# A change to a kernel

A Trainium2 kernel in raw Bass. Each change is traced through the code before it is run; then its result is given, and at the end why.

## The inputs

From the reference program:

~~~python
kernel_name = 'mk_conv_seq_d2_conv_nchw512_610ad9'
~~~

The reference program's inputs, by name, type and shape:

~~~text
x: float32 [8, 512, 32, 32]
L0_conv_norm_w: float32 [512]
L0_conv_norm_b: float32 [512]
L0_conv_qkv_w: float32 [1536, 512]
L0_conv_proj_w: float32 [512, 512]
L0_conv_proj_b: float32 [512]
L1_conv_Wq: float32 [64, 512]
L1_conv_bq: float32 [64]
L1_conv_Wv: float32 [512, 512]
L1_conv_bv: float32 [512]
L1_conv_gamma: float32 [1]
~~~

## The kernel

This version passes the check below. Parts that the changes do not touch are left out, as marked.

~~~python
from contextlib import ExitStack
import numpy as np
import concourse.bass as bass
from concourse import mybir
B, C, N = 8, 512, 1024
P = 128
KT = C // P
ST = N // P
QT = ST // 2
HEADS = 8
D = C // HEADS
HALF = 512
NH = N // HALF
GROUPS = 32
EPS = 1e-5
SCALE = float(D) ** -0.5
F32 = mybir.dt.float32
F32R = mybir.dt.float32r
ALU = mybir.AluOpType
ACT = mybir.ActivationFunctionType
AX_X = mybir.AxisListType.X
S = ("s0", "s1")
MISC = ("m0", "m1")
LAST = HEADS - 1
TILES = HEADS * ST + NH * ST
# ... lines 26 to 33 stand in the diff
    ("g", 0), ("v1", 0), ("g", 1), ("v1", 1),
    ("v1a", 2), ("max", HEADS, 0), ("v1b", 2), ("max", HEADS, 1), ("v1a", 3), ("max", HEADS, 2), ("v1b", 3),
    ("max", HEADS, 3), ("v1a", 4), ("max", HEADS, 4), ("v1b", 4), ("v1a", 5), ("max", HEADS, 5), ("v1b", 5), ("max", HEADS, 6),
    ("v1a", 6), ("max", HEADS, 7), ("v1b", 6), ("v1a", 7), ("s1",), ("v1b", 7),
)
STATS_AT = {0: (0, 1, 2), 1: (3, 4, 5), 2: (6, 7)}
MEAN_AT, VAR_AT = 3, 4
NORM_Y = {5: (0,), 6: (1, 2), 9: (3,)}
NORM_HI = {6: (0,), 7: (1,), 9: (2,), 10: (3,)}
NORM_LO = {9: (0,), 11: (1,), 12: (2,), 13: (3,)}
RESIDUAL_AT = {1: (0, 1), 2: (2, 3)}
DENOMINATORS_AT = ST + 1
INVERT1_AT = ST + 2
OUTPUT_AT = {ST + 3: 0, ST + 4: 1, ST + 5: 2, ST + 6: 3}
OUT_ORDER = (2, 3, 0, 1)
FIRST_PIECES = 4
PIECES = tuple(
# ... lines 51 to 60 left out
def unit_of(i):
    h, j = divmod(i, ST)
    if h + 2 < HEADS and j < 7:
        return ("qk", h + 2, 0, j + 1) if j < KT - 1 else ("qk", h + 2, 1, j - KT + 1)
    if h + 3 < HEADS:
        return ("qk", h + 3, 0, 0)
# ... lines 67 to 81 left out
OUT_PAIRS = ("m0", "m1", "s0", "s1")
def place(what):
    kind = what[0]
    if kind in ("v", "v1"):
        return S[what[1] % 2]
    if kind == "s":
        return S[what[2] % 2]
    if kind == "qk":
        return MISC[what[2]] if what[1] < 2 else "m0"
    if kind == "g":
        return MISC[what[1]]
    return {"pv": "acc", "proj": "m0", "den": "s1"}.get(kind) or OUT_PAIRS[what[1]]
def psum_uses():
    uses = {n: [] for n in (*S, "acc", *MISC)}
    def add(what):
        if what[0] == "max":
            for pair, w in max_uses(what[1], what[2]):
                uses[pair].append(w)
# ... lines 100 to 107 stand in the diff
    for h in range(HEADS):
        for j in range(ST):
            if max_of(h, j):
                add(("max", *max_of(h, j)))
            if h * ST + j + 1 < HEADS * ST:
                add(("s", *divmod(h * ST + j + 1, ST)))
            unit = unit_of(h * ST + j)
            if unit and unit[3] == 0:
                add(unit[:3])
    for n in range(NH):
        for m in range(KT):
            add(("out", m, n))
    for what in LAYER1:
        if what[0] not in ("v1b", "s1"):
            add(("v1", what[1]) if what[0] == "v1a" else what)
    for n in range(NH):
        add(("den", n))
# ... lines 125 to 139 left out
def filling(im, what, pair=None):
# ... lines 141 to 143 left out
def use(im, what, pair=None, done=0):
# ... lines 145 to 150 left out
def attention_kernel(nc, x, wqk, wv, wv1, wp, wq1, pb, norm_w, norm_b, bv1, bq1, gamma, group, out):
    with ExitStack() as ctx:
        def sb(name, shape, dt=F32):
            return ctx.enter_context(nc.sbuf_tensor(name, shape, dt))
        def sem(name):
            return ctx.enter_context(nc.semaphore(name))
# ... lines 157 to 161 left out
        with ExitStack() as shared:
# ... lines 163 to 167 left out
            ql_f = shared.enter_context(nc.sbuf_tensor("ql_f", [P, N], F32))
# ... lines 169 to 175 left out
        x_mid = sb("x_mid", [P, KT, N])
# ... lines 177 to 206 left out
        bank = {n: ctx.enter_context(nc.psum_tensor(f"ps_{n}", [P, N], F32)) for n in ("s0", "s1", "acc", "misc")}
        filled = {n: sem(f"{n}_filled") for n in USES}
        drained = {n: sem(f"{n}_drained") for n in USES}
        wqk_in, wv_in, w2_in = sem("wqk_in"), sem("wv_in"), sem("w2_in")
        w_hi, w_split, w2_hi, w2_split = sem("w_hi"), sem("w_split"), sem("w2_hi"), sem("w2_split")
        wqk_out, wv_out, w2_out = sem("wqk_out"), sem("wv_out"), sem("w2_out")
        consts_in, ones_set, x_loaded, mid_loaded = sem("consts_in"), sem("ones_set"), sem("x_loaded"), sem("mid_loaded")
        stat_ready, grp_filled, mean_taken = sem("stat_ready"), sem("grp_filled"), sem("mean_taken")
        var_ready, rstd_ready, y_ready = sem("var_ready"), sem("rstd_ready"), sem("y_ready")
        norm_hi, norm_lo = sem("norm_hi"), sem("norm_lo")
        g_hi, max_ready, row_back = sem("g_hi"), sem("max_ready"), [sem(f"row_back{n}") for n in range(NH)]
        tail_scaled, tail_hi, tail_lo, tail_end_lo = (
            sem(n) for n in ("tail_scaled", "tail_hi", "tail_lo", "tail_end_lo")
        )
        v_hi, mid_hi, mid_lo = sem("v_hi"), sem("mid_hi"), sem("mid_lo")
        wqk_loaded = [sem(f"wqk_loaded{i}") for i in range(2)]
        wv_loaded, wp_loaded, wp_kept, wp1_read = sem("wv_loaded"), sem("wp_loaded"), sem("wp_kept"), sem("wp1_read")
        qk_hi, k_high_in, k_low_in, q_twin = sem("qk_hi"), sem("k_high_in"), sem("k_low_in"), sem("q_twin")
        qk_twin = [sem(f"qk_twin{i}") for i in range(2)]
        e_hi, e_full, hi_done, pv_done = sem("e_hi"), sem("e_full"), sem("hi_done"), sem("pv_done")
        a_taken, b_filled, b_taken, b_added = sem("a_taken"), sem("b_filled"), sem("b_taken"), sem("b_added")
        e_added, add_hi, add_lo = sem("e_added"), sem("add_hi"), sem("add_lo")
        moved = [sem(f"moved{i}") for i in range(3)]
        wp2_loaded, wp2_read = sem("wp2_loaded"), sem("wp2_read")
        h_added, h_scaled, h_hi, h_lo, h_in = (sem(n) for n in ("h_added", "h_scaled", "h_hi", "h_lo", "h_in"))
# ... lines 232 to 238 stand in the diff
            return slice(n * HALF, (n + 1) * HALF)
        def rows_of(h):
            return slice(D * (h % 2), D * (h % 2) + D)
        def misc(pair):
            return bank["misc"][:, half(MISC.index(pair))]
        def out_bank(m, n):
            pair = OUT_PAIRS[m]
            return misc(pair) if pair in MISC else bank[pair][:, half(n)]
        def v_start(j, h):
            return j * VT + h * VB
        def head_high_v(h, j):
            return v_all[:, v_start(j, h) : v_start(j, h) + P]
        def head_low_v(h, j):
            start = v_start(j, h) + D
            return v_all[:, start : start + (P if h == LAST else D + 2)]
        def last_v_low(j):
            return v_all[:, v_start(j, LAST) : v_start(j, LAST) + D]
# ... lines 256 to 266 left out
        def heads_v(part, j):
            start = j * VT + part * D
            return v_all[:, start : start + HEADS * VB].rearrange("p (h c) -> p h c", h=HEADS)[:, :, 0:D]
        def v1_part(part, j, m):
            start = v_start(j, m if part else KT + m)
            return v_all[:, start : start + P]
        def all_v1(part, j):
            start = v_start(j, 0 if part else KT)
# ... lines 275 to 283 left out
        e_sum = [ql_f[:, half(n)] for n in range(NH)]
# ... lines 285 to 289 left out
        w2_raw = [x_mid[:, i, :] for i in range(KT)]
# ... lines 291 to 294 left out
        def _(sp):
            sp.sem_inc(out_done, 16)
# ... lines 297 to 305 left out
            sp.dma_start(x_mid[:, 0:2, :].rearrange("p k n -> p (k n)"), wv1).then_inc(w2_in, 16)
            sp.dma_start(x_mid[:, 2:4, :].rearrange("p k n -> p (k n)"), wp).then_inc(w2_in, 16)
            sp.dma_start(wq1_raw, wq1).then_inc(w2_in, 16)
            sp.wait_ge(w_split, 1)
            for h in range(2):
                for part in range(2):
                    sp.dma_start(
                        w_qk[h][:, part].rearrange("p k n -> p (k n)").bitcast(F32),
                        wqk_parts[part][:, h * KT * P : (h + 1) * KT * P].bitcast(F32),
                    ).then_inc(wqk_loaded[h], 16)
            sp.wait_ge(w_split, KT)
            for part in range(2):
                sp.dma_start(
                    qk_hl[0:HEADS, :, part, :].rearrange("h p n -> p h n"),
                    wqk_parts[part].rearrange("p (h n) -> p h n", h=HEADS).bitcast(F32),
# ... lines 321 to 326 left out
            def load_wp(p):
                sp.dma_start(w_p[p].bitcast(F32), p_hl[p]).then_inc(wp_loaded, 16)
            def load_wv(src):
                for part in range(2):
                    sp.dma_start(
                        w_v[:, part].rearrange("p k n -> p (k n)").bitcast(F32), src[:, part]
                    ).then_inc(wv_loaded, 16)
            def load_wv1(part):
                high, low = v1_hl[:, 0], v1_hl[:, 1].rearrange("p (k n) -> p k n", k=KT)
                if part == 0:
                    sp.dma_start(w_v[:, 0].rearrange("p k n -> p (k n)").bitcast(F32), high).then_inc(wv_loaded, 16)
                k = slice(part * KT // 2, (part + 1) * KT // 2)
                sp.dma_start(w_v[:, 1, k, :].bitcast(F32), low[:, k, :]).then_inc(wv_loaded, 16)
            def wait_filled(im, what):
                sp.wait_ge(filled[pair_of(what)], filling(im, what))
# ... lines 342 to 347 left out
            def move_low(im, h, n):
                s, c, done = slot_of(h), half(n), im * HEADS * NH + h * NH + n
                wait_drained(im, ("qk", h, n))
# ... lines 351 to 410 left out
                rows = rden_row[h % 2 : h % 2 + 1, :]
                sp.wait_ge(rden_out, 16 * (done + 1))
                for i in (1, 2):
                    sp.wait_ge(moved[i], 16 * (done + 1))
                for n in range(NH):
                    sp.dma_start(
                        inverse[n * D : (n + 1) * D, :], rows[:, half(n)].to_broadcast([D, HALF])
                    ).then_inc(rden_back, 16)
            def place_head(b, h):
                done = b * LAST + h
                sp.wait_ge(h_hi, done + 1)
                sp.wait_ge(h_lo, done + 1)
                if done:
                    sp.wait_ge(h_in, 16 * 2 * NH * done)
                for tile, part in ((hh, head_high), (hl, head_low)):
                    for n in range(NH):
                        sp.dma_start(
# ... lines 428 to 433 stand in the diff
                    max_row(b, h, 1)
                    if h:
# ... lines 436 to 456 stand in the diff
                    if h + 4 <= HEADS:
                        load_wqk(h + 4)
                    if h == 5:
                        wait_filled(b, ("qk", LAST, 1))
                        sp.dma_start(w_p[2].bitcast(F32), p_hl[2]).then_inc(wp2_loaded, 16)
                    if h == 5 and next_x is not None:
# ... lines 463 to 471 stand in the diff
                    if h == LAST:
                        place_head(b, LAST - 1)
                        load_wv1(0)
                        sp.wait_ge(wp1_read, b + 1)
                        load_wv1(1)
                if next_x is not None:
                    wait_filled(b, ("out", KT - 1, 1))
                    sp.dma_start(x_in[:], next_x).then_inc(x_loaded, 16)
                    wait_filled(b, ("g", 1))
                    load_wqk(0)
                for n in range(NH):
                    max_row(b, HEADS, n)
                if next_x is not None:
                    wait_filled(b, ("v1", ST - 1))
                    load_wv(v_hl)
                for n in range(NH):
                    sp.wait_ge(out_ready, b * NH + n + 1)
                    sp.dma_start(image_out[:, :, half(n)], x_mid[:, :, half(n)]).then_inc(out_done, 16)
            def store_piece(i):
                sp.wait_ge(w2_split, i + 1)
                for part, tile in enumerate((w2_high[i].bitcast(F32), w2_raw[i])):
                    if i < KT // 2:
                        dst = v1_hl[:, part, i * N : (i + 1) * N]
                    else:
                        t = NH * (i - KT // 2)
                        dst = p_hl[t : t + NH, :, part, :].rearrange("t p n -> p t n")
# ... lines 498 to 506 left out
            for part, tile in enumerate((wq1_high.bitcast(F32), wq1_raw)):
                sp.dma_start(qk_hl[HEADS, :, part, :], tile).then_inc(w2_out, 16)
# ... lines 509 to 519 left out
            sp.wait_ge(out_done, 16 + B * NH * 16)
        @program.gpsimd
        def _(pool):
# ... lines 523 to 541 left out
            def image(b, last):
# ... lines 543 to 547 left out
                def add_tile(h, j):
                    pool.wait_ge(e_hi, b * TILES + h * ST + j + 1)
                    e, total = eh[j % 2], sum_of(j // QT)
                    if j % QT == 0:
                        added(nc.gpsimd.tensor_tensor(total, e[:, half(0)].bitcast(F32), e[:, half(1)].bitcast(F32), ALU.add))
                    else:
                        for a in range(2):
                            added(nc.gpsimd.tensor_tensor(total, total, e[:, half(a)].bitcast(F32), ALU.add))
# ... lines 556 to 561 left out
                def merge_head(h):
# ... lines 563 to 565 left out
                    nc.gpsimd.tensor_tensor(hf[:, c], ha[:, half(0)], ha_other[:], ALU.add).then_inc(h_added, 1)
                    pool.wait_ge(h_added, done + 1)
                    pool.wait_ge(b_taken, b * UNITS + NH * (h + 1))
                    nc.gpsimd.tensor_tensor(hf[:, c], hf[:, c], hb[:], ALU.add).then_inc(b_added, 1)
# ... lines 570 to 614 left out
                for n in range(NH):
                    for i, m in enumerate(OUT_ORDER):
# ... lines 617 to 621 left out
                        x_part = x_mid[:, m, half(n)]
                        added = nc.gpsimd.tensor_tensor(x_part, outs[m], x_part, ALU.add)
# ... lines 624 to 627 left out
        def _(act):
            act.sem_inc(t1_drained, 1)
            act.wait_ge(wqk_in, 16)
            for i in range(KT):
                c = slice(i * N, (i + 1) * N)
                nc.scalar.activation(wqk_high[:, c], wqk_raw[:, c], ACT.Copy).then_inc(w_hi, 1)
# ... lines 634 to 637 left out
            def wait_filled(im, what, pair=None):
                act.wait_ge(filled[pair or pair_of(what)], filling(im, what, pair))
            def split_v(im, j, layer):
                wait_filled(im, (("v", "v1")[layer], j))
                ps = bank[S[j % 2]][:, 0:C]
# ... lines 643 to 646 left out
                nc.scalar.activation(dst, ps, ACT.Copy).then_inc(v_hi, 1)
            def split_qk(im, h, n):
                wait_filled(im, ("qk", h, n))
                nc.scalar.activation(q_hh[slot_of(h)][:, half(n)], misc(pair_of(("qk", h, n))), ACT.Copy).then_inc(qk_hi, 1)
            def exp_high(b, i, src, width, scale):
                act.wait_ge(hi_done, 1 + b * TILES + max(i - 1, 0))
                if i > 1:
                    act.wait_ge(e_added, b * ADD_STEPS + steps_before(i - 1))
                nc.scalar.activation(eh[i % 2][:, 0:width], src, ACT.Exp, scale=scale).then_inc(e_hi, 1)
            def exp_full(src, scale):
                nc.scalar.activation(src, src, ACT.Exp, scale=scale).then_inc(e_full, 1)
            def head_exp_high(im, i):
                wait_filled(im, ("s", *divmod(i, ST)))
                exp_high(im, i, bank[S[i % 2]][:], N, SCALE)
            def head_exp_full(i):
                exp_full(bank[S[i % 2]][:], SCALE)
            def prologue(im, steps):
# ... lines 664 to 670 stand in the diff
                    act.wait_ge(wv_out, 16)
                head_exp_high(im, 0)
                head_exp_full(0)
            for k in range(KT):
                norm_hi_part(0, k)
            act.wait_ge(wv_in, 16)
            nc.scalar.activation(w_v[:, 0], wv_f[:, 1], ACT.Copy).then_inc(w_hi, 1)
            act.wait_ge(w2_in, 3 * 16)
            for raw, high in (*zip(w2_raw, w2_high), (wq1_raw, wq1_high)):
                nc.scalar.activation(high, raw, ACT.Copy).then_inc(w2_hi, 1)
            act.wait_ge(wqk_out, 2 * 16)
            prologue(0, FIRST_PROLOGUE)
            def image(b, last):
                def high_sum(h, n):
                    unit = b * UNITS + NH * h + n
                    act.wait_ge(e_added, b * ADD_STEPS + steps_before(h * ST + (n + 1) * QT))
                    act.wait_ge(b_filled, unit)
                    nc.scalar.activation(e_high[:], sum_of(n), ACT.Copy).then_inc(add_hi, 1)
                def copy_a(h, n):
# ... lines 690 to 694 left out
                    nc.scalar.activation(ha[:, half(n)], bank["acc"][:, half(0)], ACT.Copy).then_inc(a_taken, 1)
                def copy_b(h, n):
                    act.wait_ge(b_filled, b * UNITS + NH * h + n + 1)
                    ps = bank["acc"][:, half(1)]
                    if n == 0:
                        if b or h:
                            act.wait_ge(b_added, b * LAST + h)
                        nc.scalar.activation(hb[0 : D + 1, :], ps[0 : D + 1, :], ACT.Copy).then_inc(b_taken, 1)
                    else:
                        act.wait_ge(den_spread[0], 16 * (b * LAST + h + 1))
                        nc.scalar.activation(hb[D:P, :], ps[0:D, :], ACT.Copy)
                        nc.scalar.activation(den_row(h), ps[D : D + 1, :], ACT.Copy).then_inc(b_taken, 1)
                def head_hi(h):
                    done = b * LAST + h
                    act.wait_ge(h_scaled, done + 1)
                    if done:
                        act.wait_ge(h_in, 16 * 2 * NH * done)
                    nc.scalar.activation(head_high[:], hf[:, half(0)], ACT.Copy).then_inc(h_hi, 1)
                def tail_hi_piece(i):
                    if i < len(PIECES) - 1:
                        act.wait_ge(tail_scaled, b * (len(PIECES) - 1) + i + 1)
                    else:
                        act.wait_ge(drained["acc"], use(b, ("pv",), done=1))
                    r = rows_of(LAST)
                    nc.scalar.activation(hh[3][r, tail_queries(i)], hf[r, tail_columns(i)], ACT.Copy).then_inc(tail_hi, 1)
                for h in range(HEADS):
                    for j in range(ST):
                        i = h * ST + j
                        split = {2: (h + 2, 0), 6: (h + 2, 1)}.get(j) if h + 2 < HEADS else None
                        if i + 1 < HEADS * ST:
                            head_exp_high(b, i + 1)
                            head_exp_full(i + 1)
                        if h < LAST and j % QT == QT - 1:
                            copy_a(h, j // QT)
                            high_sum(h, j // QT)
                        if split:
                            split_qk(b, *split)
                        if h and j == 0:
# ... lines 733 to 742 stand in the diff
                    nc.scalar.activation(xh[:, m, half(n)], x_mid[:, m, half(n)], ACT.Copy).then_inc(mid_hi, 1)
                tail_hi_piece(FIRST_PIECES - 1)
                tail_hi_piece(FIRST_PIECES)
                mid_hi_part(0, 0)
                mid_hi_part(1, 0)
                tail_hi_piece(FIRST_PIECES + 1)
                for m in range(2, KT):
                    mid_hi_part(m, 0)
                for m in range(KT):
                    mid_hi_part(m, 1)
                def split_g(n):
                    wait_filled(b, ("g", n))
                    for dst, r in ((q_hh[0], slice(0, P)), (k_h1[0], slice(0, D)), (k_hl[0], slice(0, D))):
                        last_part = nc.scalar.activation(
                            dst[r, half(n)], misc(MISC[n])[r, :], ACT.Identity, bias=bq_c[r, :]
                        )
                    last_part.then_inc(g_hi, 1)
                def exp1_high(i):
                    act.wait_ge(t1_filled, b * NH * ST + i + 1)
                    exp_high(b, HEADS * ST + i, bank["s0"][:, half(i % 2)], HALF, 1.0)
                for what in LAYER1:
                    if what[0] == "g":
                        split_g(what[1])
                    if what[0] in ("v1", "v1b"):
                        split_v(b, what[1], 1)
                    if what[0] == "s1":
                        exp1_high(0)
                def copy_outputs():
# ... lines 771 to 777 stand in the diff
                    nc.scalar.activation(hf[:, half(0)], bank["s1"][:, half(0)], ACT.Copy).then_inc(drained["s1"], 1)
# ... lines 779 to 784 stand in the diff
                        nc.scalar.activation(
                            x_mid[:, k, :], x_mid[:, k, :], ACT.Identity, bias=gb_c[:, k : k + 1]
                        ).then_inc(residual, 1)
                    if i == ST:
                        copy_outputs()
                        sum_high_part(0)
                    if not last:
                        for k in NORM_HI.get(i, ()):
                            norm_hi_part(b + 1, k)
                sum_high_part(1)
                copy_denominators()
            for b in range(B):
                image(b, b == B - 1)
                if b + 1 < B:
                    prologue(b + 1, PROLOGUE)
        @program.vector
        def _(dve):
            for n in drained:
# ... lines 803 to 825 left out
            def group_mean(im, link):
                dve.wait_ge(stat_ready, im * 2 + 1)
                dve.wait_ge(grp_filled, im * 2 + 1)
                nc.vector.tensor_copy(mean_c, bank["s1"][:, HALF : HALF + KT]).then_inc(mean_taken, 1)
# ... lines 830 to 832 left out
                nc.vector.tensor_tensor(dev_c, dev_c, mv[:, :, 1], ALU.add).then_inc(stat_ready, 1)
            def group_variance(im, link):
                dve.wait_ge(grp_filled, im * 2 + 2)
                nc.vector.tensor_scalar(var_c, bank["s1"][:, HALF : HALF + KT], EPS, None, ALU.add).then_inc(var_ready, 1)
# ... lines 837 to 843 left out
            def norm_lo_part(im, k):
                dve.wait_ge(norm_hi, im * KT + k + 1)
                nc.vector.scalar_tensor_tensor(
                    out=xl[:, k, :], in0=x_in[:, k, :], scalar=nb_c[:, k : k + 1],
                    in1=xh[:, k, :].bitcast(F32), op0=ALU.add, op1=ALU.subtract,
                ).then_inc(norm_lo, 1)
            def wait_filled(im, what, pair=None):
                dve.wait_ge(filled[pair or pair_of(what)], filling(im, what, pair))
            def drain(ins, what, pair=None):
                ins.then_inc(drained[pair or pair_of(what)], 1)
            def split_v_lo(im, j, layer):
                dve.wait_ge(v_hi, im * 2 * ST + layer * ST + j + 1)
                ps = bank[S[j % 2]][:, 0:C]
# ... lines 857 to 862 left out
            def lo_qk(im, h, n):
                s, c, ps = slot_of(h), half(n), misc(pair_of(("qk", h, n)))
                dve.wait_ge(qk_hi, im * HEADS * NH + h * NH + n + 1)
                drain(nc.vector.tensor_tensor(q_lm[s][:, c], ps, q_hh[s][:, c].bitcast(F32), ALU.subtract), ("qk", h, n))
            def row_max(im, h, t, only=None):
                for n, (pair, what) in enumerate(max_uses(h, t)):
                    if only not in (None, n):
                        continue
                    wait_filled(im, what)
                    if pair == "acc":
                        ps = bank["acc"][:].rearrange("p (a n) -> p a n", a=NH)
                        drain(nc.vector.reduce_max(mx_half[h % 2][:, t, :], ps, AX_X), what)
                    else:
                        drain(nc.vector.reduce_max(mx_half[h % 2][:, t, n : n + 1], misc(pair), AX_X), what)
            def full_max(im, h, n):
                for t in (n * QT + QT - 2, n * QT + QT - 1):
                    pair, what = max_uses(h, t)[-1]
                    dve.wait_ge(drained[pair], use(im, what, done=1))
                tiles = slice(n * QT, (n + 1) * QT)
                nc.vector.reduce_max(mx[h % 2][:, tiles], mx_half[h % 2][:, tiles, :], AX_X).then_inc(max_ready, 1)
            def prologue(im, steps):
# ... lines 884 to 890 stand in the diff
                        if what[2] == QT - 1:
                            full_max(im, 0, 0)
            dve.wait_ge(x_loaded, 16)
            for i in range(KT * NH):
                last_stats = statistics(i)
            channel_moments(first_link, last_stats)
            group_mean(0, first_link)
            group_variance(0, first_link)
            for k in range(KT):
                norm_y(k)
            for k in range(KT):
                norm_lo_part(0, k)
            dve.wait_ge(w_hi, KT + 1)
            nc.vector.tensor_tensor(w_v[:, 1], wv_f[:, 1], w_v[:, 0].bitcast(F32), ALU.subtract).then_inc(w_split, 1)
            assert first_links[0] == START_LINKS, first_links
            prologue(0, FIRST_PROLOGUE)
            def image(b, last):
# ... lines 908 to 910 left out
                    steps[0] += 1
                    dve.wait_ge(dve_step, b * DVE_LINKS + START_LINKS + steps[0])
                def exp_lo(i, emptied, src, width):
                    dve.wait_ge(e_full, b * TILES + i + 1)
                    dve.wait_ge(pv_done, 1 + b * TILES + max(i - 1, 0))
                    nc.vector.tensor_tensor(
                        el[i % 2][:, 0:width], src, eh[i % 2][:, 0:width].bitcast(F32), ALU.subtract
                    ).then_inc(emptied, 1)
                def head_exp_lo(h, j, a):
                    i, c = h * ST + j, half(a)
                    if a == 0:
                        dve.wait_ge(e_full, b * TILES + i + 1)
                        dve.wait_ge(pv_done, 1 + b * TILES + max(i - 1, 0))
                    low = nc.vector.tensor_tensor(el[i % 2][:, c], bank[S[j % 2]][:, c], eh[i % 2][:, c].bitcast(F32), ALU.subtract)
                    if a:
                        low.then_inc(drained[S[j % 2]], 1)
                def add_proj(m, n):
# ... lines 928 to 934 stand in the diff
                            out=x_part, in0=misc("m0"), scalar=pb_c[:, m : m + 1], in1=x_part, op0=ALU.add, op1=ALU.add
                        ),
                        what,
                    )
                def invert_denominators(h):
                    for n in range(NH):
                        dve.wait_ge(den_spread[n], 16 * (b * LAST + h + 1))
                    nc.vector.reciprocal(rden_c[:], den_c[:]).then_inc(rden_ready, 1)
                def normalise_piece(i):
                    n, piece = PIECES[i]
                    r, c = rows_of(LAST), tail_columns(i)
                    ps = bank["acc"][:, half(n)]
                    if i == 0:
                        dve.wait_ge(add_lo, (b + 1) * UNITS)
                    if i == FIRST_PIECES:
                        dve.wait_ge(h_lo, (b + 1) * LAST)
                    link(nc.vector.reciprocal(hf[r, c], ps[D:P, piece]))
# ... lines 952 to 954 left out
                for h in range(HEADS):
                    for j in range(ST):
# ... lines 957 to 965 left out
                        if work and work[:4:3] == ("qk", KT - 1):
# ... lines 967 to 978 left out
                def add_out(m, n):
                    what = ("out", m, n)
                    wait_filled(b, what)
                    x_part = x_mid[:, m, half(n)]
                    if (m, n) in WHOLE:
                        added = nc.vector.scalar_tensor_tensor(
                            out=x_part, in0=out_bank(m, n), scalar=pb_c[:, m : m + 1], in1=x_part, op0=ALU.add, op1=ALU.add
                        )
                    else:
                        added = nc.vector.tensor_tensor(x_part, out_bank(m, n), x_part, ALU.add)
                    drain(added, what)
                def mid_lo_part(m, n):
# ... lines 991 to 993 left out
                    nc.vector.tensor_tensor(
                        xl[:, m, half(n)], x_mid[:, m, half(n)], xh[:, m, half(n)].bitcast(F32), ALU.subtract
# ... lines 996 to 1009 left out
                def lo_g(n):
                    dve.wait_ge(g_hi, b * NH + n + 1)
                    for dst, r in ((q_lm[0], slice(0, D)), (k_hl[0], slice(D, P))):
                        low = nc.vector.scalar_tensor_tensor(
                            out=dst[r, half(n)], in0=misc(MISC[n])[r, :], scalar=bq_c[r, :],
                            in1=q_hh[0][r, half(n)].bitcast(F32), op0=ALU.add, op1=ALU.subtract,
# ... lines 1016 to 1018 left out
                    if what[0] == "g":
                        lo_g(what[1])
                    if what[0] in ("v1", "v1b"):
                        split_v_lo(b, what[1], 1)
                    if what[0] == "max":
                        row_max(b, *what[1:])
                        if what[2] % QT == QT - 1:
                            full_max(b, HEADS, what[2] // QT)
                def out_of(m):
                    return bank[("acc", "misc")[m // 2]][:, half(m % 2)]
                den = bank["s1"][:, half(0)]
                def scale_output(n, m):
                    src = out_of(m) if n else outs[m]
                    return nc.vector.scalar_tensor_tensor(
                        out=outs[m], in0=src, scalar=gamma_c, in1=hf[:, half(1)], op0=ALU.mult, op1=ALU.mult
                    )
                def add_exponentials(i):
# ... lines 1036 to 1045 stand in the diff
                    nc.vector.tensor_tensor(
                        sum_low[n], e_sum[n], sum_high[n].bitcast(F32), ALU.subtract
                    ).then_inc(sum_lo, 1)
                for i in range(NH * ST):
                    if i == ST:
                        for pair in MISC:
                            wait_filled(b, ("o", 0), pair)
                            drain(nc.vector.tensor_copy(hl_f[:, half(MISC.index(pair))], misc(pair)), ("o", 0), pair)
                    add_exponentials(i)
                    exp_lo(HEADS * ST + i, t1_drained, bank["s0"][:, half(i % 2)], HALF)
                    if i == ST:
                        sum_low_part(0)
                    if i == INVERT1_AT:
                        wait_filled(b, ("den", 0))
                        drain(nc.vector.reciprocal(hf[:, half(1)], den), ("den", 0))
                        dve.wait_ge(drained["s1"], use(b, ("den", 0), done=1))
                        for pair in MISC:
# ... lines 1063 to 1066 left out
                    if not last:
                        if i == min(STATS_AT):
                            dve.wait_ge(x_loaded, (b + 2) * 16)
                        for k in STATS_AT.get(i, ()):
# ... lines 1071 to 1077 left out
                        for k in NORM_Y.get(i, ()):
                            norm_y(k)
                        for k in NORM_LO.get(i, ()):
# ... lines 1081 to 1100 left out
        def _(pe):
# ... lines 1102 to 1105 left out
            def group_average(im, which, values):
                pe.wait_ge(stat_ready, im * 2 + which + 1)
                nc.tensor.matmul(bank["s1"][:, HALF : HALF + KT], grp[:], values, start=True, stop=True).then_inc(
# ... lines 1109 to 1121 left out
            def project_v(im, j, layer, ks=range(KT)):
# ... lines 1123 to 1128 left out
                for k in ks:
                    last = product(
                        bank[S[j % 2]][:, 0:C], (xh[:, k, t], xl[:, k, t]), (w_v[:, 0, k, :], w_v[:, 1, k, :]),
# ... lines 1132 to 1135 left out
            def qk_part(im, h, n, k):
                what = ("qk", h, n)
                w = w_qk[h % 2]
                if k == 0:
                    wait_free(im, what)
                    if n == 0:
                        pe.wait_ge(wqk_loaded[h % 2], 16 * (im * (HEADS // 2 + (h + 1) % 2) + h // 2 + 2))
                last = product(
                    misc(place(what)), (w[:, 0, k, :], w[:, 1, k, :]), (xh[:, k, half(n)], xl[:, k, half(n)]),
                    k == 0, k == KT - 1,
                )
                if k == KT - 1:
                    fill(last, what)
            def max_part(im, h, t, only=None):
                s = slot_of(h)
                uses = max_uses(h, t)
                for n in range(NH):
# ... lines 1153 to 1165 left out
                    ps = bank["acc"][:, half(n)] if pair == "acc" else misc(pair)
# ... lines 1167 to 1179 left out
            def head_scores(im, h, j):
                what = ("s", h, j)
                wait_free(im, what)
                if j % QT == 0:
                    pe.wait_ge(row_back[j // QT], 16 * (im * (HEADS + 1) + h + 1))
                if j == 0:
                    pe.wait_ge(qk_twin[h % 2], 16 * (im * (HEADS // 2) + h // 2 + 1))
                for a, (key, n) in enumerate(key_tiles(j)):
                    last = scores(h, bank[S[j % 2]][:, half(a)], slice(key * P, (key + 1) * P), n)
                fill(last, what)
            def prologue(im, steps):
                pe.wait_ge(norm_lo, (im + 1) * KT)
                for what in steps:
                    if what[0] == "v":
                        if steps is FIRST_PROLOGUE and what[1] == 0:
                            pe.wait_ge(w_split, KT + 1)
                        project_v(im, what[1], 0)
                    if what[0] == "va":
# ... lines 1198 to 1208 stand in the diff
                head_scores(im, 0, 0)
                qk_part(im, 2, 0, 0)
            def image(b, last_image):
                a_bank, b_bank = (bank["acc"][:, half(i)] for i in range(2))
                def head_sums(h, j):
                    i = h * ST + j
                    pe.wait_ge(e_hi, b * TILES + i + 1)
                    for a in range(2):
                        nc.tensor.matmul(b_bank[0 : D + 2, :], ones_after, eh[i % 2][:, half(a)], start=False, stop=False)
                def head_pv_hi(h, j, a):
                    i = h * ST + j
                    n, t = divmod(j, QT)
                    if a == 0:
                        if i == 0:
                            wait_free(b, ("pv",))
                        if t == 0:
                            pe.wait_ge(a_taken, b * UNITS + NH * h + n)
# ... lines 1226 to 1232 left out
                def last_pv_hi(j, a):
# ... lines 1234 to 1241 left out
                    ps, moving = bank["acc"][:, half(n)], eh[i % 2][:, half(a)]
# ... lines 1243 to 1246 left out
                def last_pv_lo(j):
                    i = LAST * ST + j
                    wait_drained(b, ("s", LAST, j))
                    for a, (key, n) in enumerate(key_tiles(j)):
                        last = nc.tensor.matmul(
                            bank["acc"][:, half(n)], head_low_v(LAST, key), el[i % 2][:, half(a)],
# ... lines 1253 to 1311 left out
                def unit(work):
                    if work and work[0] == "qk":
                        qk_part(b, *work[1:])
# ... lines 1315 to 1351 left out
                def project_g(n):
                    what = ("g", n)
                    if n == 0:
                        pe.wait_ge(wqk_loaded[0], 16 * (b * (HEADS // 2 + 1) + HEADS // 2 + 2))
                    wait_free(b, what)
                    w = w_qk[0]
                    for k in range(KT):
                        pe.wait_ge(mid_lo, b * NH * KT + n * KT + k + 1)
                        last = product(
                            misc(place(what)), (w[:, 0, k, :], w[:, 1, k, :]), (xh[:, k, half(n)], xl[:, k, half(n)]),
                            k == 0, k == KT - 1,
                        )
                    fill(last, what)
                def scores1(i):
                    n, j = divmod(i, ST)
                    if j == 0:
                        pe.wait_ge(row_back[n], 16 * (b + 1) * (HEADS + 1))
# ... lines 1369 to 1374 stand in the diff
                        project_g(what[1])
                    if what[0] == "v1":
                        project_v(b, what[1], 1)
                    if what[0] == "v1a":
                        project_v(b, what[1], 1, range(KT // 2))
                    if what[0] == "v1b":
                        project_v(b, what[1], 1, range(KT // 2, KT))
                    if what[0] == "max":
                        max_part(b, *what[1:])
                    if what[0] == "s1":
                        scores1(0)
                den = bank["s1"][:, half(0)]
                def out_of(m):
                    return bank[("acc", "misc")[m // 2]][:, half(m % 2)]
                def out_pair(m):
                    return MISC[m - 2] if m >= 2 else "acc"
                def pv_hi1(n, j):
# ... lines 1392 to 1410 left out
                def denominators1(n):
                    wait_free(b, ("den", n))
                    pe.wait_ge(sum_hi, b * NH + n + 1)
                    nc.tensor.matmul(den, ones, sum_high[n], start=True, stop=False)
                    pe.wait_ge(sum_lo, b * NH + n + 1)
# ... lines 1416 to 1473 left out
~~~

## The check

Each version is built for the chip and then run in the instruction-level simulator with its race detector on. The run must end, and the outputs must be finite and agree with the reference within bounds. A version can fail by a data race, a semaphore race, a deadlock, NaN or inf, wrong values, a read of memory that it has not written, or a refusal by the build. The simulator fills memory that was never written with NaN and refuses most reads of bytes that still belong to an earlier tile.

## Change 1, to the kernel above

~~~diff
--- before.py
+++ after.py
@@ -26,8 +26,8 @@
 MAX_AHEAD = 7
 PROLOGUE = (
     ("v", 0), ("v", 1), ("qk", 0, 0), ("qk", 0, 1), ("v", 2), ("qk", 1, 0), ("v", 3), ("max", 0, 0),
-    ("qka", 1, 1), ("max", 0, 1), ("qkb", 1, 1), ("va", 4), ("max", 0, 2), ("vb", 4), ("va", 5), ("max", 0, 3), ("vb", 5),
-    ("va", 6), ("max", 0, 4), ("vb", 6), ("max", 0, 5), ("va", 7), ("max", 0, 6), ("vb", 7),
+    ("qk", 1, 1), ("va", 4), ("max", 0, 1), ("vb", 4), ("va", 5), ("max", 0, 2), ("vb", 5), ("va", 6), ("max", 0, 3), ("vb", 6),
+    ("max", 0, 4), ("va", 7), ("max", 0, 5), ("vb", 7), ("max", 0, 6),
 )
 FIRST_PROLOGUE = PROLOGUE[2:4] + PROLOGUE[0:2] + PROLOGUE[4:]
 LAYER1 = (
@@ -100,8 +100,8 @@
         else:
             uses[place(what)].append(what)
     for what in PROLOGUE:
-        if what[0] not in ("vb", "qkb"):
-            add(({"va": "v", "qka": "qk"}.get(what[0], what[0]), *what[1:]))
+        if what[0] != "vb":
+            add(("v", what[1]) if what[0] == "va" else what)
     add(("s", 0, 0))
     add(("qk", 2, 0))
     add(("pv",))
@@ -232,7 +232,7 @@
         den_spread = [sem(f"den_spread{n}") for n in range(NH)]
         rden_ready, rden_out, rden_back = (sem(n) for n in ("rden_ready", "rden_out", "rden_back"))
         t1_filled, t1_drained = sem("t1_filled"), sem("t1_drained")
-        e_summed, sum_hi, sum_lo = sem("e_summed"), sem("sum_hi"), sem("sum_lo")
+        e_copied, e_summed, sum_hi, sum_lo = sem("e_copied"), sem("e_summed"), sem("sum_hi"), sem("sum_lo")
         residual, o_scaled = sem("residual"), sem("o_scaled")
         out_ready, out_done, dve_step = sem("out_ready"), sem("out_done"), sem("dve_step")
         def half(n):
@@ -428,6 +428,12 @@
                             tile[set_of(h // 2)][rows_of(h), half(n)].bitcast(F32), part[n * D : (n + 1) * D, :].bitcast(F32)
                         ).then_inc(h_in, 16)
             def image(b, image_x, image_out, next_x):
+                def load_x_part(k):
+                    if k == 0:
+                        sp.wait_ge(out_done, 16 + b * NH * 16)
+                    else:
+                        sp.wait_ge(mid_loaded, 16 * (b * KT + k))
+                    sp.dma_start(x_mid[:, k, :], image_x[:, k, :]).then_inc(mid_loaded, 16)
                 for h in range(HEADS):
                     if h:
                         move_a(b, h - 1, 1)
@@ -436,21 +442,24 @@
                         spread_denominators(b, h - 1, 1)
                     if h > 1:
                         place_head(b, h - 2)
-                    if h == LAST:
-                        wait_filled(b, ("s", LAST - 1, ST - 1))
-                        load_wp(3)
                     if h:
                         store_inverses(b, h - 1)
                     if h + 2 < HEADS:
                         move_high(b, h + 2, 0)
                     if h:
                         return_inverses(b, h - 1)
+                    if h == LAST:
+                        wait_filled(b, ("s", LAST - 1, ST - 1))
+                        load_wp(3)
                     if h + 2 < HEADS:
                         move_low(b, h + 2, 0)
                         twin_q(b, h + 2, 0)
                     if h < LAST:
                         move_a(b, h, 0)
                         max_row(b, h + 1, 0)
+                    if 0 < h <= KT:
+                        load_x_part(h - 1)
+                    if h < LAST:
                         spread_denominators(b, h, 0)
                     if h + 2 < HEADS:
                         moves(b, h + 2, 1)
@@ -463,9 +472,6 @@
                         load_wqk(1)
                     if h + 2 < HEADS:
                         twin(b, h + 2)
-                    if h == 1:
-                        sp.wait_ge(out_done, 16 + b * NH * 16)
-                        sp.dma_start(x_mid[:], image_x).then_inc(mid_loaded, 16)
                     if h == 2:
                         wait_filled(b, ("v", ST - 1))
                         load_wp(1)
@@ -664,7 +670,7 @@
                 for what in steps:
                     if what[0] in ("v", "vb"):
                         split_v(im, what[1], 0)
-                    if what[0] in ("qk", "qkb"):
+                    if what[0] == "qk":
                         split_qk(im, *what[1:])
                 if steps is FIRST_PROLOGUE:
                     act.wait_ge(w2_out, (2 * KT + 2) * 16)
@@ -733,10 +739,10 @@
                             copy_b(h - 1, 1)
                         if h < LAST and j == QT:
                             copy_b(h, 0)
+                        if h and j == (ST - 2 if h < LAST else ST - 3):
+                            head_hi(h - 1)
                         if h == LAST and j > QT:
                             tail_hi_piece(j - QT - 1)
-                        if h and j == ST - 2:
-                            head_hi(h - 1)
                 def mid_hi_part(m, n):
                     what = ("out", m, n)
                     act.wait_ge(drained[pair_of(what)], use(b, what, done=1))
@@ -771,7 +777,7 @@
                     act.wait_ge(pv_done, 1 + b * TILES + (HEADS + 1) * ST)
                     nc.scalar.activation(hh_f[:], bank["acc"][:], ACT.Copy).then_inc(drained["acc"], 1)
                 def sum_high_part(n):
-                    act.wait_ge(e_summed, (b * NH + n) * ST + ST)
+                    act.wait_ge(e_summed, (b * NH + n + 1) * (ST - 1))
                     nc.scalar.activation(sum_high[n], e_sum[n], ACT.Copy).then_inc(sum_hi, 1)
                 def copy_denominators():
                     wait_filled(b, ("den", 1))
@@ -779,6 +785,8 @@
                 for i in range(NH * ST):
                     if i:
                         exp1_high(i)
+                    if i % ST == 1:
+                        nc.scalar.activation(e_sum[i // ST], bank["s0"][:, half((i - 1) % 2)], ACT.Copy).then_inc(e_copied, 1)
                     exp_full(bank["s0"][:, half(i % 2)], 1.0)
                     for k in RESIDUAL_AT.get(i, ()):
                         act.wait_ge(mid_lo, (b + 1) * NH * KT)
@@ -884,7 +892,7 @@
                 for what in steps:
                     if what[0] in ("v", "vb"):
                         split_v_lo(im, what[1], 0)
-                    if what[0] in ("qk", "qkb"):
+                    if what[0] == "qk":
                         lo_qk(im, *what[1:])
                     if what[0] == "max":
                         row_max(im, *what[1:])
@@ -928,7 +936,7 @@
                     what = ("proj", m, n)
                     wait_filled(b, what)
                     if what == PROJECT[0]:
-                        dve.wait_ge(mid_loaded, 16 * (b + 1))
+                        dve.wait_ge(mid_loaded, 16 * (b + 1) * KT)
                     x_part = x_mid[:, m, half(n)]
                     drain(
                         nc.vector.scalar_tensor_tensor(
@@ -1036,10 +1044,11 @@
                     n, j = divmod(i, ST)
                     part = bank["s0"][:, half(i % 2)]
                     dve.wait_ge(e_full, (b * (HEADS + NH) + HEADS) * ST + i + 1)
-                    if j == 0:
-                        nc.vector.tensor_copy(e_sum[n], part).then_inc(e_summed, 1)
-                    else:
-                        dve.wait_ge(e_summed, (b * NH + n) * ST + j)
+                    if j == 1:
+                        dve.wait_ge(e_copied, b * NH + n + 1)
+                    if j > 1:
+                        dve.wait_ge(e_summed, (b * NH + n) * (ST - 1) + j - 1)
+                    if j:
                         nc.vector.tensor_tensor(e_sum[n], part, e_sum[n], ALU.add).then_inc(e_summed, 1)
                 def sum_low_part(n):
                     dve.wait_ge(sum_hi, b * NH + n + 1)
@@ -1198,11 +1207,8 @@
                         project_v(im, what[1], 0, range(KT // 2))
                     if what[0] == "vb":
                         project_v(im, what[1], 0, range(KT // 2, KT))
-                    if what[0] in ("qk", "qka"):
-                        for k in range(KT if what[0] == "qk" else KT // 2):
-                            qk_part(im, *what[1:], k)
-                    if what[0] == "qkb":
-                        for k in range(KT // 2, KT):
+                    if what[0] == "qk":
+                        for k in range(KT):
                             qk_part(im, *what[1:], k)
                     if what[0] == "max":
                         max_part(im, *what[1:])
@@ -1369,6 +1375,8 @@
                     if i == 0:
                         wait_drained(b, ("v1", ST - 2))
                     pe.wait_ge(t1_drained, 1 + b * NH * ST + max(i - 1, 0))
+                    if j == 2:
+                        pe.wait_ge(e_copied, b * NH + n + 1)
                     scores(HEADS, bank["s0"][:, half(i % 2)], slice(j * P, (j + 1) * P), n).then_inc(t1_filled, 1)
                 for what in LAYER1:
                     if what[0] == "g":
~~~

### Trace

1. The hunks in order.
 - PROLOGUE loses `qka`/`qkb`; `("qk", 1, 1)` is whole and the max steps shift.
 - psum_uses drops the same kinds.
 - New semaphore `e_copied`.
 - SP gets `load_x_part(k)`, writing `x_mid[:, k, :]`, `mid_loaded` += 16 per part. `load_wp(3)` moves behind `return_inverses`; the whole-tile x_mid load goes.
 - ACT and DVE prologues test only "qk". ACT's `head_hi` moves before `tail_hi_piece`, at j=5 for the last head.
 - `sum_high_part` counts 7 per half. ACT now copies an exponential tile from bank s0 into `e_sum[n]` (half of ql_f).
 - DVE waits `mid_loaded` 64 per image; `add_exponentials` skips j=0.
 - PE prologue drops the split qk; `scores1` waits `e_copied` at j=2.

2. Prologue. Do PE, ACT, DVE and the use list still agree? PE issues qk(1,1) k=0..3, v4 first half, max 1, v4 second half. `add(("v", what[1]) if what[0] == "va" else what)` records qk(1,1), v4, max 1. ACT splits v4 at "vb", and DVE takes max 1 before vb 4, matching PE fill order. Every v 0..7 and max 0..6 remains. FIRST_PROLOGUE slices [2:4], [0:2], [4:], still qk(0,0), qk(0,1), v0, v1. `full_max(im, 0, 0)` still fires at max 3. The bodies of max_uses and max_part are partly left out.

3. x_mid parts. Image 0: k=0 at h=1 waits `out_done` ≥ 16, met by `sp.sem_inc(out_done, 16)`. k=1,2,3 at h=2,3,4 wait 16, 32, 48. Image 1: k=0 waits 48 on out_done, then 80, 96, 112. DVE waits `16 * (b + 1) * KT`: 64, then 128. Each part is issued after the last one's full 16, so no partial counts mix. Between images, out_done follows the DVE wait, so part 3 has landed.

4. Could the earlier load at h=1 overwrite w2_raw, which aliases x_mid, in image 0? ACT waits `w2_out, (2 * KT + 2) * 16` = 160 (8 pieces plus 2) in FIRST_PROLOGUE. SP at h=1 has run `move_a(b, 0, 1)`; its wait is left out, but a move of ha must follow ACT's `a_taken`, which is later than that wait. This closes on ACT's 160 wait.

5. `load_wp(3)` is only later, and its wait for s(6,7) goes with it. Can SP block? `return_inverses(6)` needs `rden_out`, which comes from head 6's denominators, the second half of them copied by ACT early in head 7. The PE wait for w_p[3] is left out. No printed line makes head 6's denominators depend on it.

6. `head_hi(6)` at j=5. ACT has issued exponentials through j=6 by then. It waits `h_scaled`; the producer is left out. It comes ahead of tail piece 0, and DVE's `dve.wait_ge(h_lo, (b + 1) * LAST)` at piece 4 only gets its supply sooner. No printed cycle.

7. e_sum counts. DVE increments e_summed at j=1..7, 7 per half. First j=2 waits 0+1; j=7 waits 6; n=1, j=2 waits 7+1=8. `sum_high_part(0)` waits 7 and (1) waits 14. For b=1, n=0 it is 21. Consistent. DVE at j=1 waits e_copied b·2+n+1, and ACT makes one copy at i=1 and one at i=9. ACT issues that copy before exp_full(1), whose e_full DVE needs anyway, so there is no cycle. PE's scores1(2) and (10) wait it, so half(0) is not overwritten before ACT reads it. PSUM to SBUF on ScalarE with fp32 is legal.

8. What orders the new copy after its producer? `nc.scalar.activation(e_sum[i // ST], bank["s0"][:, half((i - 1) % 2)], ...)` at i=1 reads s0 half 0, written in place by `exp_full` at i=0, which increments e_full. ACT waits on no e_full before the copy. Between them stands `exp1_high(1)`. It waits t1_filled ≥ 2, but scores1(1) waits only `t1_drained` ≥ 1, the initial one. It also waits hi_done ≥ 1+64, covering tiles through 63, not 64, and e_added, unrelated. At i=9, t1_filled ≥ 10 rests on t1_drained ≥ 9, so tiles 0..7 are drained and tile 8 is not. No semaphore path leads from exp_full(i-1) to the copy, only queue order.

9. Is queue order enough? The Trainium skill (VectorE page) says a same-engine read-after-write is not made safe by order, and names a ScalarE case; it also says one intervening DVE op removed the staleness in measurement, and here exp1_high, an ACT op, intervenes. The chip may thus return right values. The kernel's own style is stricter. DVE waits `e_summed` although exp_lo stands between two adds, and full_max waits its own drains. Pool waits `h_added` on itself. ACT shows no unwaited read of its own output elsewhere. So a completion wait is missing.

10. Second question: who else touches s0 half 0 then? DVE after e_full(64) runs `exp_lo(64)`, reading `bank["s0"][:, half(0)]`. ACT's copy at i=1 reads the same bank and all partitions. DVE's e_copied wait stands only at j=1, after exp_lo at j=0. ACT does not wait for t1_drained. Nothing orders the two reads. The Trainium skill (PSUM page) says two engines on one bank and quadrant collide, reads against reads included. The same holds at i=9. The earlier form did both reads on DVE, so it had no such pair. With ACT delayed only by exp1_high(1), they can overlap readily.

11. PE's next write into half 0, scores1(2), waits both t1_drained and e_copied, so write-after-read is covered.

12. Ranking. Steps 8 and 10 both sit at the first i=1 trip of image 0's layer 1, and both are unordered accesses of s0 half 0. Earlier changed places close as far as printed. The forecast is a data race on this copy. The doubt is whether the detector takes ACT queue order as enough and ignores two reads of one bank.

Verdict before the run: it fails with a data race (chance of passing: 39 in 100).

### Result

The version failed with a data race.

~~~text
RaceCondition: Single-core race (core 0)
READ(ps_s0) without proper synchronization with prior op WRITE(ps_s0) which is Activation instruction #252, but this READ is only synchronized with Activation instructions through #249.
Prior Instruction I-7046 : ACT Activation out=[dt.float32@ps_s0_set:[[1024, 128], [1, 512]]] in=[dt.float32@ps_s0_set:[[1024, 128], [1, 512]], 0, 1, 0] func=ActivationFunctionType.Exp  update:S[e_full]++1
Current Instruction I-7051 : ACT Activation out=[dt.float32@ql_f_set:[[1024, 128], [1, 512]]] in=[dt.float32@ps_s0_set:[[1024, 128], [1, 512]], 0, 1, 0] func=ActivationFunctionType.Copy  update:S[e_copied]++1
~~~

## Trying a fix

Step 8 found this: I-7051, the Copy into `ql_f` counted by `e_copied`, reads `ps_s0` with ACT's own completions known only through #249, while I-7046, #252, is the `exp_full` that wrote it. A wait on `t1_drained` covers that and step 10's DVE read, at i=1 and i=9.

~~~diff
--- before.py
+++ after.py
@@ -787,4 +787,5 @@
                         exp1_high(i)
                     if i % ST == 1:
+                        act.wait_ge(t1_drained, 1 + b * NH * ST + i)
                         nc.scalar.activation(e_sum[i // ST], bank["s0"][:, half((i - 1) % 2)], ACT.Copy).then_inc(e_copied, 1)
                     exp_full(bank["s0"][:, half(i % 2)], 1.0)
~~~

The count is reached only when `exp_lo` of tile i-1 ends, and that waited for the `e_full` of the same tile, so both the write and DVE's read precede the copy. That `exp_lo` needs no `e_copied` of its half, so no cycle appears, and the next increment needs a later `e_full`. What remains is a hidden fault in left-out uses of `ql_f`, now written by ACT, or in the moved SP loads. Chance of passing: 85 in 100.

The patched version passed the check.

The run confirms that the one wait clears the reported pair at both trips, and that the moved SP loads, `head_hi` and counts pass the check; the patched version was not run on a chip. The patch cures the fault and keeps the whole change. A wait on `e_full` alone would have ordered the copy after the write but left it unordered against `exp_lo`'s read of the same bank.

## Why change 1 failed

The rule, from the message: queue order on ACT does not order a read after its own engine's write; a completion wait or an explicit drain must. Before the change DVE made this read behind its own `dve.wait_ge(e_full, ...)`, and made `exp_lo`'s read in turn after it.

On a chip (not run) the reported pair is unclear: the Trainium skill's VectorE page denies that order suffices, yet measured one intervening op removing staleness on DVE, and `exp1_high(1)` intervenes here. Separately, its PSUM page makes simultaneous ACT and DVE reads of one bank and quadrant a collision, and in the failing version nothing orders the copy against `exp_lo` of the same tile.

The trace in hindsight. The forecast was right, and step 8 decided it. The result settles step 12's doubt in part: the checker does not accept ACT queue order. Whether it objects to two reads of one bank remains open, since the first run stopped at the write-then-read pair and the patched version orders both. Step 10's second hazard is closed by the same wait. Steps 2, 4, 5 and 6 leaned on left-out lines (`max_uses`, the `move_a` wait, the wait for `w_p[3]`, the `h_scaled` producer), and step 8 called `e_added` unrelated without `steps_before` printed; the patched version keeps those prologue, SP and `head_hi` edits and passes with them.

To carry over. When a read of a tile in PSUM or SBUF moves from a consumer engine onto the engine that wrote the tile, check that the consumer's completion wait (here on `e_full`) moves with it or is covered by a later count such as `t1_drained`, and, for a tile in PSUM, that any remaining reader on another engine is ordered against the new read where both touch one bank and quadrant.
